# A change to a kernel

A Trainium2 kernel in raw Bass. Each change is traced through the code before it is run; then its result is given, and at the end why.

## The inputs

From the reference program:

~~~python
kernel_name = 'mk_gnn_preln_d2_gnn_r32_623a99'
~~~

The reference program's inputs, by name, type and shape:

~~~text
x: float32 [3125, 64]
src: int32 [103125]
dst: int32 [103125]
edge_attr_64: float32 [103125, 64]
edge_weight: float32 [103125]
L0_gnn_We1: float32 [192, 64]
L0_gnn_be1: float32 [64]
L0_gnn_We2: float32 [64, 64]
L0_gnn_be2: float32 [64]
L0_gnn_We3: float32 [64, 64]
L0_gnn_be3: float32 [64]
L0_gnn_Wn1: float32 [128, 64]
L0_gnn_bn1: float32 [64]
L0_gnn_Wn2: float32 [64, 64]
L0_gnn_bn2: float32 [64]
L0_gnn_Wn3: float32 [64, 64]
L0_gnn_bn3: float32 [64]
L1_gnn_var_u: float32 [64, 8]
L1_gnn_var_c: float32 [8]
L1_gnn_var_w: float32 [8, 64, 64]
L1_gnn_var_b: float32 [64]
~~~

## The kernel

This version passes the check below. Parts that the changes do not touch are left out, as marked.

~~~python
from contextlib import ExitStack
import concourse.bass as bass
from concourse import mybir
F32 = mybir.dt.float32
I32 = mybir.dt.int32
BF16 = mybir.dt.bfloat16
ALU = mybir.AluOpType
ACT = mybir.ActivationFunctionType
AX_X = mybir.AxisListType.X
N = 3125
E = 103125
D = 64
M = 8
P = 125
NB = N // P
NT = E // P
TG = 3
NG = NT // TG
GE = TG * P
PAIRS = NG // 2
TRASH = N
ROWS = N + P
IC = 75
NIC = NT // IC
DC = D + 1
ZC = M * D
RB = 4
TURNS = NG // RB
WG = 64
WT = 16
CB = 4
NCH = -(-NB // CB)
CW = CB * P
EPS = 1e-5
ROUND = 1.5 * 2.0 ** 23
PARTS = 3
TW = 256
def chunk_blocks(c):
    return range(c * CB, min(NB, c * CB + CB))
def chunk_cols(c):
    return c * CW, min(N, c * CW + CW)
def build_gnn(nc, a, out):
    tA = nc.dram_tensor("table_src", (N, D), F32, kind="Internal").ap()
    tB = nc.dram_tensor("table_dst", (N, D), F32, kind="Internal").ap()
    tU = nc.dram_tensor("table_logit_src", (N, M), F32, kind="Internal").ap()
    tV = nc.dram_tensor("table_logit_dst", (N, M), F32, kind="Internal").ap()
    tZ = nc.dram_tensor("table_value_dst", (N * M, D), F32, kind="Internal").ap()
    tLo = nc.dram_tensor("sources_mod_p", (E,), BF16, kind="Internal").ap()
    tZrow = tZ.rearrange("(n m) f -> n (m f)", m=M)
    sum0 = [nc.dram_tensor(f"sum0_{q}", (ROWS, DC), F32, kind="Internal").ap() for q in range(TG)]
    sum1 = [nc.dram_tensor(f"sum1_{q}", (ROWS, D), F32, kind="Internal").ap() for q in range(TG)]
    with ExitStack() as ctx:
        def sb(name, shape, dt=F32):
            return ctx.enter_context(nc.sbuf_tensor(name, shape, dt))
        def sem(name):
            return ctx.enter_context(nc.semaphore(name))
        pair = [ctx.enter_context(nc.psum_tensor(f"banks{k}", [128, 1024], F32)) for k in range(4)]
        bank = [pair[k // 2][:, k % 2 * 512:(k % 2 + 1) * 512] for k in range(8)]
# ... lines 59 to 110 left out
        X = sb("X", [128, RB, TG, 2 * D])
        Y = sb("Y", [P, 2, TG, D])
        XT = sb("XT", [128, RB, GE])
        H1 = sb("H1", [DC, RB, GE])
        H2 = sb("H2", [P, RB, TG, DC])
        KB = sb("KB", [P, RB, GE], I32)
        S = sb("S", [P, RB, TG, P])
        SL = sb("SL", [P, 2, TG, P])
        dd = sb("dd", [P, 4, TG])
        C = sb("C", [P, 2, TG, DC])
        C1 = sb("C1", [P, RB, TG, D])
        slot_s = sb("slot_s", [P, RB, TG], I32)
        slot_d = sb("slot_d", [P, 2, TG], I32)
        slot_c = sb("slot_c", [P, RB, TG], I32)
        U = sb("U", [P, RB, TG, M])
        V = sb("V", [P, 2, TG, M])
        Z = sb("Z", [P, 2, TG, ZC])
        zero = Z[:].rearrange("p j q f -> p (j q f)")[:, 0:(NB + 1) * DC].rearrange("p (b f) -> p b f", f=DC)
        KBT = sb("KBT", [WG, RB, GE], I32)
        OT = sb("OT", [WG, RB, GE])
        BW = sb("BW", [WG, RB, D])
        VW = sb("VW", [WG, RB, M])
        L = sb("L", [P, RB, TG, M])
        EX = sb("EX", [P, RB, TG, M])
# ... lines 135 to 137 left out
        LOB = abf[:, 0:RB * GE // 2].bitcast(BF16).rearrange("p (j e) -> p j e", j=RB)
        TM = abf[:, RB * GE // 2:RB * GE // 2 + TG * NB * M].rearrange("p (q h m) -> p q h m", q=TG, m=M)
# ... lines 140 to 147 left out
        OLT = H2[:].rearrange("p j q f -> p (j q f)")[:, 0:RB * GE // 2].bitcast(BF16).rearrange(
            "p (j e) -> p j e", j=RB)
        HM = r8[:]
        flat = Z[:].rearrange("p j q f -> p (j q f)")
        at_oe, at_oh, at_end = RB * TG * WT * M, RB * TG * (WT * M + WG), RB * TG * (WT * M + WG + WT)
        Q = flat[:, 0:at_oe].rearrange("p (j q n m) -> p j q n m", j=RB, q=TG, m=M)
        OE = flat[:, at_oe:at_oh].rearrange("p (j q n) -> p j q n", j=RB, q=TG)
        OH = flat[:, at_oh:at_end].rearrange("p (j q n) -> p j q n", j=RB, q=TG)
        ZW = X[:, :, :, 0:D]
        R = XT
# ... lines 158 to 192 left out
        lo_load = [sem(f"lo_load{j}") for j in range(RB)]
        u_HM, u_log, u_max, u_sum, u_rec, u_scale, u_head, u_OH = (
            sem(f"u_{n}") for n in ("HM", "log", "max", "sum", "rec", "scale", "head", "OH"))
        u_OLT, u_cand, u_TM, u_sel = sem("u_OLT"), sem("u_cand"), sem("u_TM"), sem("u_sel")
        u_OT, u_V, u_S, u_L, u_EX, u_Q, u_R, u_RS, u_C, u_CS = (
            sem(f"u_{n}") for n in ("OT", "V", "S", "L", "EX", "Q", "R", "RS", "C", "CS"))
        slots_ready = [sem(f"slots_ready{l}") for l in range(2)]
# ... lines 200 to 210 left out
            def __init__(self):
                self.n, self.at = 0, {}
            def add(self, *names):
                for name in names:
                    self.n += 1
                    self.at[name] = self.n
        dv, ac, pe_ = Steps(), Steps(), Steps()
        dv.add("rawf", "hi1", "hi2", "hi3", "lo", "ones0", "ones2", "onesH1", "onesH2", "neg_u", "pads", "padd", "w_ex")
        for k in range(6):
            dv.add(("turned", k), ("turned_f", k))
        dv.add("sh1", "sh2", "sh3")
        dv.add("mean", "xc", "sq", "var", "rstd", "norm", "relu")
        for c in range(NCH):
            dv.add(("ab", c))
        for c in range(NCH):
            dv.add(("agg", c))
        for c in range(NCH):
            dv.add(("x1", c))
        dv.add("mean'", "xc'", "sq'", "var'", "rstd'", "norm'", "relu'")
        for b in range(NB):
            dv.add(("z", b), ("u", b))
        dv.add("u1", "r1", "u2", "r2", "u3", "y01", "y012", "yx", "y")
        ac.add("std")
        for c in range(NCH):
            ac.add(("hT", c))
        for c in range(NCH):
            ac.add(("g1", c))
        for c in range(NCH):
            ac.add(("g2", c))
        ac.add("std'")
        for c in range(NCH):
            ac.add(("h'T", c))
        for k in range(6):
            pe_.add(("turn", k))
        for c in range(NCH):
            pe_.add(("hT", c))
        for c in range(NCH):
            pe_.add(("ab", c))
        for s in ("agg", "g1", "g2", "x1"):
            for c in range(NCH):
                pe_.add((s, c))
        for c in range(NCH):
            pe_.add(("h'T", c))
        for b in range(NB):
            pe_.add(("z", b))
        def done_dve(eng, name):
            eng.wait_ge(dve_step, dv.at[name])
        def done_act(eng, name):
            eng.wait_ge(act_step, ac.at[name])
        def done_pe(eng, name):
            eng.wait_ge(pe_step, pe_.at[name])
        DEPTH = 4
        def over_groups(eng, body):
            for s in range(2 * RB):
                body(s // RB, s % RB)
            with eng.Fori(2, TURNS) as t:
                for j in range(RB):
                    body(t, j)
            for s in range(TURNS * RB, NG + DEPTH):
                body(s // RB, s % RB)
        def back(step, t, j, k):
            jk = (j - k) % RB
            tk = t + (j - k - jk) // RB
            if not isinstance(t, int) or 0 <= RB * tk + jk < NG:
                step(tk, jk)
        def done(eng, counter, t, j, k=0):
            g = RB * t + j - k
            if not isinstance(t, int) or g >= 0:
                eng.wait_ge(counter, g + 1)
        def load_flag(eng):
            eng.wait_ge(flag_ready, 1)
            return eng.value_load(flag_i[0:1, 0:1], min_val=0, max_val=1)
        edge_in = a["edge_attr_64"]
        nodes = "(b p) f -> p b f"
        VAT = 256
        WIN_SPAN = 20
        WL = 19
        block = ctx.enter_context(nc.Block())
        @block.sync
        def _(sp):
            sp.dma_start(rawi[:, 0], a["src"].rearrange("(c q p) -> q c p", q=IC, p=P)).then_inc(idx_in, 16)
            sp.dma_start(rawi[:, 1], a["dst"].rearrange("(c q p) -> q c p", q=IC, p=P)).then_inc(idx_in, 16)
            sp.dma_start(raw[:, 2], a["edge_weight"].rearrange("(c q p) -> q c p", q=IC, p=P)).then_inc(idx_in, 16)
            sp.dma_start(x[:], a["x"].rearrange(nodes, p=P)).then_inc(x_in, 16)
            We1 = a["L0_gnn_We1"]
            loads = [
                (w_ex[0:D, :], We1[0:D, :]),
                (w_ab[0:D, 0:D], We1[D:2 * D, :]),
                (w_ab[0:D, D:2 * D], We1[2 * D:3 * D, :]),
                (w_ab[D:DC, 0:D], a["L0_gnn_be1"].unsqueeze(0)),
                (w2[0:D, :], a["L0_gnn_We2"]), (w2[D:DC, :], a["L0_gnn_be2"].unsqueeze(0)),
                (w3[0:D, :], a["L0_gnn_We3"]), (w3[D:DC, :], a["L0_gnn_be3"].unsqueeze(0)),
                (wn1h[0:D, :], a["L0_gnn_Wn1"][0:D, :]), (wn1h[D:DC, :], a["L0_gnn_bn1"].unsqueeze(0)),
                (wn1a[:], a["L0_gnn_Wn1"][D:2 * D, :]),
                (wn2[0:D, :], a["L0_gnn_Wn2"]), (wn2[D:DC, :], a["L0_gnn_bn2"].unsqueeze(0)),
                (wn3[0:D, :], a["L0_gnn_Wn3"]), (wn3[D:DC, :], a["L0_gnn_bn3"].unsqueeze(0)),
                (w_z[:], a["L1_gnn_var_w"].rearrange("m c d -> c m d")),
                (w_u[0:D, M:2 * M], a["L1_gnn_var_u"]), (w_u[D:DC, M:2 * M], a["L1_gnn_var_c"].unsqueeze(0)),
                (vb[:], a["L1_gnn_var_b"].partition_broadcast(P)),
            ]
            sp.wait_ge(pool_memset, 1)
            for dst, src in loads:
                sp.dma_start(dst, src).then_inc(weights_in, 16)
            for q in range(TG):
                sp.dma_start(sum0[q].rearrange(nodes, p=P), zero).then_inc(zero_out, 16)
                sp.dma_start(sum1[q].rearrange(nodes, p=P), zero[:, :, 0:D]).then_inc(zero_out, 16)
            done_dve(sp, "lo")
            sp.dma_start(tLo.rearrange("(c q p) -> q c p", q=IC, p=P), lo_bf).then_inc(lo_out, 16)
            done_dve(sp, ("ab", NCH - 1))
            sp.dma_start(tA.rearrange(nodes, p=P), ab[:, :, 0:D]).then_inc(table_out, 16)
            sp.dma_start(tB.rearrange(nodes, p=P), ab[:, :, D:2 * D]).then_inc(table_out, 16)
            flag_ = load_flag(sp)
            with sp.If(flag_):
                def rows0w(t, j):
                    g = RB * t + j
                    done(sp, f_T, t, j, RB)
                    sp.dma_start(X[0:P, j, :, 0:D], edge_in[bass.ds(g * GE, GE), :].rearrange("(q p) f -> p q f", p=P)
                                 ).then_inc(x_load[j], 16)
                    done(sp, f_OT, t, j, RB)
                    sp.sem_inc(sp_go, 1)
                    sp.dma_start(KBT[:, j, :], a["dst"][bass.ds(g * GE, GE)].partition_broadcast(WG)
                                 ).then_inc(kbt_load[0][j], 16)
                    done(sp, f_h1, t, j, RB)
# ... lines 334 to 339 left out
                def rows0(i, j):
                    g = 2 * i + j
                    sp.wait_ge(pe_g[0], g * PE0 + P0_T)
                    sp.wait_ge(dve_g[0], g * DVE0 + D0_S)
                    sp.dma_start(X[0:P, j, :, 0:D], edge_in[bass.ds(g * GE, GE), :].rearrange("(q p) f -> p q f", p=P)
                                 ).then_inc(rows_in[0][j], 16)
                    sp.dma_start(KB[:, j, :], a["dst"][bass.ds(g * GE, GE)].partition_broadcast(P)
                                 ).then_inc(rows_in[0][j], 16)
# ... lines 348 to 362 left out
                def rows1w(t, j):
                    g = RB * t + j
                    done(sp, u_V, t, j, RB)
                    sp.sem_inc(sp_go, 1)
                    first = sp.value_load(base_gi[0:1, bass.ds(g, 1)], min_val=0, max_val=N - WG)
                    sp.dma_start(VW[:, j, :], tV[bass.ds(first, WG), :]).then_inc(bw_load[j], 16)
                    done(sp, u_C, t, j, RB)
                    sp.sem_inc(sp_go, 1)
                    for q in range(TG):
                        first = sp.value_load(base_ti[0:1, bass.ds(g * TG + q, 1)], min_val=0, max_val=N - WT)
                        sp.dma_start(ZW[:, j, q, :], tZ[bass.ds(first * M, WT * M), :]).then_inc(zw_load[j], 16)
# ... lines 374 to 378 left out
                def rows1(i, j):
                    g = 2 * i + j
                    sp.wait_ge(dve_g[1], g * DVE1 + D1_S)
                    sp.dma_start(KB[:, j, :], a["src"][bass.ds(g * GE, GE)].partition_broadcast(P)
                                 ).then_inc(rows_in[1][j], 16)
                with sp.Fori(0, PAIRS) as i:
                    rows1(i, 0)
                    rows1(i, 1)
                rows1(PAIRS, 0)
            for q in range(TG):
                sp.wait_ge(scat[1][q], 16 * NG)
            for q in range(TG):
                sp.dma_start(sm[:, q, :, 0:D], sum1[q][0:N, :].rearrange(nodes, p=P)).then_inc(sums1_in, 16)
            done_dve(sp, "y")
            sp.dma_start(out.rearrange(nodes, p=P), h[:]).then_inc(y_out, 16)
            sp.wait_ge(y_out, 16)
        @block.gpsimd
        def _(pool):
            pool.memset(w_ab[:], 0.0)
            pool.memset(w_u[:], 0.0)
            pool.memset(zero, 0.0).then_inc(pool_memset, 1)
            pool.memset(ident[:], 0.0).then_inc(const_ready, 1)
            pool.wait_ge(const_ready, 1)
            pool.affine_select(out=ident[:], in_=ident[:], compare_op=ALU.not_equal, fill=1.0, base=0,
                               pattern=[[-1, 128]], channel_multiplier=1).then_inc(const_ready, 1)
            pool.wait_ge(const_ready, 2)
            pool.memset(tri[:], 1.0).then_inc(const_ready, 1)
            pool.wait_ge(const_ready, 3)
            pool.affine_select(out=tri[:], in_=tri[:], compare_op=ALU.is_gt, fill=0.0, base=0,
                               pattern=[[-1, P]], channel_multiplier=1).then_inc(const_ready, 1)
            pool.iota(trash[:], [[0, 1]], base=TRASH, channel_multiplier=1,
                      allow_small_or_imprecise_dtypes=True).then_inc(const_ready, 1)
            pool.iota(part[:], [[0, 1]], base=0, channel_multiplier=1,
                      allow_small_or_imprecise_dtypes=True).then_inc(const_ready, 1)
            pool.iota(iota_g[:], [[1, WG]], base=0, channel_multiplier=0,
                      allow_small_or_imprecise_dtypes=True).then_inc(const_ready, 1)
            def gathers0w(t, j):
                done(pool, slots_ready[0], t, j)
                pool.sem_inc(pool_go, 1)
                for q in range(TG):
                    pool.indirect_dma_start(X[0:P, j, q, D:2 * D], None, tA,
                                            bass.IndirectOffsetOnAxis(ap=slot_s[:, j, q:q + 1], axis=0)
                                            ).then_inc(gat_a[0][j][q], 16)
            def scatters1w(t, j):
                done(pool, u_CS, t, j)
                for q in range(TG):
                    pool.wait_ge(scat[1][q], 16 * (RB * t + j))
                    pool.sem_inc(retired[1], 1)
                    pool.indirect_dma_start(sum1[q], bass.IndirectOffsetOnAxis(ap=slot_c[:, j, q:q + 1], axis=0),
                                            C1[:, j, q, :], None, compute_op=ALU.add).then_inc(scat[1][q], 16)
            def body1w(t, j):
                back(scatters1w, t, j, 4)
            def gathers(l, i, j):
                g = 2 * i + j
                pool.wait_ge(slots_ready[l], g + 1)
                pool.sem_inc(pool_go, 1)
                for q in range(TG):
                    to_a = X[0:P, j, q, D:2 * D] if l == 0 else U[:, j, q, :]
                    to_b = Y[:, j, q, :] if l == 0 else Z[:, j, q, :]
                    pool.indirect_dma_start(to_a, None, tA if l == 0 else tU,
                                            bass.IndirectOffsetOnAxis(ap=slot_s[:, j, q:q + 1], axis=0)
                                            ).then_inc(gat_a[l][j][q], 16)
                    pool.indirect_dma_start(to_b, None, tB if l == 0 else tZrow,
                                            bass.IndirectOffsetOnAxis(ap=slot_d[:, j, q:q + 1], axis=0)
                                            ).then_inc(gat_b[l][j][q], 16)
                    if l == 1:
                        pool.indirect_dma_start(V[:, j, q, :], None, tV,
                                                bass.IndirectOffsetOnAxis(ap=slot_d[:, j, q:q + 1], axis=0)
                                                ).then_inc(gat_v[j][q], 16)
            def scatters(l, i, j):
                g = 2 * i + j
                for q in range(TG):
                    pool.wait_ge(scat[l][q], 16 * g)
                    pool.sem_inc(retired[l], 1)
                pool.wait_ge(dve_g[l], g * (DVE0, DVE1)[l] + (D0_C, D1_C)[l] + 2 * (DVE0, DVE1)[l])
                pool.sem_inc(pool_go, 1)
                for q in range(TG):
                    pool.indirect_dma_start((sum0, sum1)[l][q],
                                            bass.IndirectOffsetOnAxis(ap=slot_c[:, j, q:q + 1], axis=0),
                                            (C, C1)[l][:, j, q, :], None, compute_op=ALU.add
                                            ).then_inc(scat[l][q], 16)
            for l in range(2):
                if l == 0:
                    pool.wait_ge(table_out, 32)
                    pool.wait_ge(zero_out, 16 * 2 * TG)
                else:
                    pool.wait_ge(table_out, 64)
                    pool.wait_ge(z_out[0], 16 * (NB - NB // 2))
                    pool.wait_ge(z_out[1], 16 * (NB // 2))
                flag_ = load_flag(pool)
                with pool.If(flag_):
                    if l == 0:
                        over_groups(pool, lambda t, j: back(gathers0w, t, j, 0))
                    else:
                        over_groups(pool, body1w)
                with pool.Else():
                    gathers(l, 0, 0)
                    with pool.Fori(0, PAIRS) as i:
                        gathers(l, i, 1)
                        scatters(l, i, 0)
# ... lines 479 to 482 left out
        def _(act):
            def norm_std(name, var):
                done_dve(act, var)
                act.activation(st[:, 2], st[:, 1], ACT.Sqrt, bias=eps_col[:, 0:1], scale=1.0 / D).then_inc(act_step, 1)
            def slots(l, i, j):
                g = 2 * i + j
                act.copy(slot_s[:, j, :], src_i[:, bass.ds(g * TG, TG)])
                act.copy(slot_d[:, j, :], dst_i[:, bass.ds(g * TG, TG)]).then_inc(slots_ready[l], 1)
            norm_std("std", "var")
            for c in range(NCH):
                lo, hi = chunk_cols(c)
                done_pe(act, ("hT", c))
                act.copy(hT[0:D, lo:hi], bank[c % 2][0:D, 0:hi - lo]).then_inc(act_step, 1)
            def group0(i, j):
                g = 2 * i + j
                act.wait_ge(pe_g[0], (g + 2) * PE0 + P0_T)
                act.copy(XT[:, j, :], bank[j % 2][:, 0:GE]).then_inc(act_g[0], 1)
                slots(0, i + 1, j)
                act.wait_ge(pe_g[0], (g + 2) * PE0 + P0_H1)
                act.activation(H1[0:D, j, :], bank[2 + j % 2][0:D, 0:GE], ACT.Relu).then_inc(act_g[0], 1)
                act.wait_ge(pe_g[0], (g + 2) * PE0 + P0_H2)
                act.activation(H2[:, j, :, 0:D], bank[4 + j % 2][0:P, 0:TG * D].rearrange("p (q f) -> p q f", q=TG),
                               ACT.Relu).then_inc(act_g[0], 1)
# ... lines 506 to 509 left out
            def slots_w(l, t, j):
                act.copy(slot_s[:, j, :], src_i[:, bass.ds((RB * t + j) * TG, TG)]).then_inc(slots_ready[l], 1)
            def turned_w(t, j):
                done(act, f_T, t, j)
                done(act, f_h1, t, j, RB)
                act.copy(XT[:, j, :], bank[j % 2][:, 0:GE]).then_inc(f_XT, 1)
                slots_w(0, t + 1, j)
            def hidden1_w(t, j):
                done(act, f_h1, t, j)
                done(act, f_h2, t, j, RB)
                act.activation(H1[0:D, j, :], bank[2 + j % 2][0:D, 0:GE], ACT.Relu).then_inc(f_H1, 1)
            def hidden2_w(t, j):
                done(act, f_h2, t, j)
                done(act, f_seg, t, j, RB)
                act.activation(H2[:, j, :, 0:D], bank[4 + j % 2][0:P, 0:TG * D].rearrange("p (q f) -> p q f", q=TG),
                               ACT.Relu).then_inc(f_H2, 1)
            def sources0_w(t, j):
                done(act, f_SL, t, j, RB)
                act.dma_start(KB[:, j, :], a["src"][bass.ds((RB * t + j) * GE, GE)].partition_broadcast(P)
                              ).then_inc(kb_load[0][j], 16)
            def body0w(t, j):
                back(sources0_w, t, j, -2)
                back(turned_w, t, j, 0)
                back(hidden1_w, t, j, 1)
                back(hidden2_w, t, j, 2)
            flag_ = load_flag(act)
            with act.If(flag_):
                for j in range(RB):
                    slots_w(0, 0, j)
                sources0_w(0, 0)
                sources0_w(0, 1)
                over_groups(act, body0w)
            with act.Else():
                slots(0, 0, 0)
                slots(0, 0, 1)
                with act.Fori(0, PAIRS) as i:
                    group0(i, 0)
                    group0(i, 1)
                group0(PAIRS, 0)
                for c in range(NCH):
                    lo, hi = chunk_cols(c)
                    act.wait_ge(sum_pe, c + 1)
                    act.copy(sT[:, lo:hi], bank[c % 2][0:DC, 0:hi - lo]).then_inc(sum_act, 1)
                act.wait_ge(sum_act, NCH)
                act.sem_inc(sT_ready, 1)
            for s, to in (("g1", hT), ("g2", nT2)):
                for c in range(NCH):
                    lo, hi = chunk_cols(c)
                    done_pe(act, (s, c))
                    act.activation(to[0:D, lo:hi], bank[c % 2][0:D, 0:hi - lo], ACT.Relu).then_inc(act_step, 1)
            norm_std("std'", "var'")
            for c in range(NCH):
                lo, hi = chunk_cols(c)
                done_pe(act, ("h'T", c))
                act.copy(hT[0:D, lo:hi], bank[c % 2][0:D, 0:hi - lo]).then_inc(act_step, 1)
            def group1(i, j):
                g = 2 * i + j
                act.wait_ge(dve_g[1], (g + 2) * DVE1 + D1_SUB)
                act.activation(EX[:, j], L[:, j], ACT.Exp).then_inc(act_g[1], 1)
                act.wait_ge(pe_g[1], (g + 2) * PE1 + P1_C)
                slots(1, i + 1, j)
            def exps_w(t, j):
                done(act, u_L, t, j)
                done(act, u_Q, t, j, RB)
                act.activation(EX[:, j], L[:, j], ACT.Exp).then_inc(u_EX, 1)
            def reduced_w(t, j):
                done(act, u_R, t, j)
                done(act, u_C, t, j, RB)
                act.copy(R[:, j, :], bank[2 + j % 2][:, 0:GE]).then_inc(u_RS, 1)
            def combined_w(t, j):
                g = RB * t + j
                done(act, u_C, t, j)
                act.wait_ge(retired[1], TG * g)
                act.copy(slot_c[:, j, :], slot_all[:, bass.ds(g * TG, TG)])
                act.copy(C1[:, j], bank[4 + j % 2][0:P, 0:TG * D].rearrange("p (q f) -> p q f", q=TG)).then_inc(u_CS, 1)
            def rows1_w(t, j):
                at = bass.ds((RB * t + j) * GE, GE)
                done(act, u_OT, t, j, RB)
                act.dma_start(KBT[:, j, :], a["dst"][at].partition_broadcast(WG)).then_inc(kbt_load[1][j], 16)
                done(act, u_S, t, j, RB)
                act.dma_start(KB[:, j, :], a["src"][at].partition_broadcast(P)).then_inc(kb_load[1][j], 16)
                done(act, u_OLT, t, j, RB)
                act.dma_start(LOB[:, j, :], tLo[at].partition_broadcast(P)).then_inc(lo_load[j], 16)
            def body1w(t, j):
                back(rows1_w, t, j, -2)
                back(reduced_w, t, j, 2)
                back(combined_w, t, j, 3)
                back(exps_w, t, j, 1)
            flag_ = load_flag(act)
            with act.If(flag_):
                act.wait_ge(f_dd, 1)
                act.wait_ge(lo_out, 16)
                done_dve(act, "u3")
                rows1_w(0, 0)
                rows1_w(0, 1)
                over_groups(act, body1w)
            with act.Else():
                slots(1, 0, 0)
                slots(1, 0, 1)
                with act.Fori(0, PAIRS) as i:
                    group1(i, 0)
                    group1(i, 1)
                group1(PAIRS, 0)
        @block.vector
        def _(dve):
            def step(ins):
                ins.then_inc(dve_step, 1)
            windows = [0]
            def win(ins):
                windows[0] += 1
                ins.then_inc(win_dve, 1)
                dve.wait_ge(win_dve, windows[0])
            def layer_norm(t):
                step(dve.tensor_reduce(st[:, 0], x[:], AX_X, ALU.add))
                done_dve(dve, "mean" + t)
                step(dve.scalar_tensor_tensor(out=h[:], in0=st[:, 0].unsqueeze(2).to_broadcast([P, NB, D]),
                                              scalar=-1.0 / D, in1=x[:], op0=ALU.mult, op1=ALU.add))
                done_dve(dve, "xc" + t)
                step(dve.tensor_tensor(sq, h[:], h[:], ALU.mult))
                done_dve(dve, "sq" + t)
                step(dve.tensor_reduce(st[:, 1], sq, AX_X, ALU.add))
                done_act(dve, "std" + t)
                step(dve.reciprocal(st[:, 3], st[:, 2]))
                done_dve(dve, "rstd" + t)
                step(dve.tensor_tensor(h[:], h[:], st[:, 3].unsqueeze(2).to_broadcast([P, NB, D]), ALU.mult))
                done_dve(dve, "norm" + t)
                step(dve.tensor_scalar(h[:], h[:], 0.0, None, ALU.max))
            dve.memset(eps_col[:], EPS)
            win(dve.memset(ones[:], 1.0))
            win(dve.memset(sT[:], 0.0))
            dve.wait_ge(idx_in, 48)
            step(dve.tensor_copy(raw[:, 0:2], rawi))
            def blocks_of(to, from_, names):
                step(dve.tensor_scalar(to, from_, 1.0 / P, -(P - 1) / 2.0 / P, ALU.mult, ALU.add))
                done_dve(dve, names[0])
                step(dve.tensor_scalar(to, to, ROUND, None, ALU.add))
                done_dve(dve, names[1])
                step(dve.tensor_scalar(to, to, -ROUND, None, ALU.add))
                done_dve(dve, names[2])
# ... lines 649 to 733 left out
            def group0(i, j):
                g = 2 * i + j
                base = (g + 2) * DVE0
                equal_rows(0, i, j, dst_f)
                for q in range(TG):
                    dve.wait_ge(gat_a[0][j][q], (i + 1) * 16)
                    dve.wait_ge(gat_b[0][j][q], (i + 1) * 16)
                dve.tensor_tensor(X[0:P, j, :, D:2 * D], X[0:P, j, :, D:2 * D], Y[:, j], ALU.add).then_inc(dve_g[0], 1)
                dve.wait_ge(pe_g[0], (g + 2) * PE0 + P0_C)
                dve.tensor_copy(C[:, j], bank[6 + j % 2][0:P, 0:TG * DC].rearrange("p (q f) -> p q f", q=TG)
                                ).then_inc(dve_g[0], 1)
            def window_t(t, j):
                dve.wait_ge(kbt_load[0][j], (t + 1) * 16)
                done(dve, f_h1, t, j, RB)
                dve.tensor_scalar(OT[:, j, :], KBT[:, j, :], base_p[0:WG, bass.ds(RB * t + j, 1)], None,
                                  ALU.is_equal).then_inc(f_OT, 1)
            def window_e(t, j):
                done(dve, f_seg, t, j, RB)
                dve.tensor_tensor(OE[:, j], iota_g[:].unsqueeze(1).to_broadcast([P, TG, WG]),
                                  rel_g[:, bass.ds((RB * t + j) * TG, TG)].unsqueeze(2).to_broadcast([P, TG, WG]),
                                  ALU.is_equal).then_inc(f_OE, 1)
            def add_window(t, j):
                done(dve, f_seg, t, j)
                done(dve, f_acc, t, j, 1)
                first = dve.value_load(base_gi[0:1, bass.ds(RB * t + j, 1)], min_val=0, max_val=N - WG)
                to = sT[:, bass.ds(first, WG)]
                dve.tensor_tensor(to, to, bank[6 + j % 2][0:DC, 0:WG], ALU.add).then_inc(f_acc, 1)
            def same_before(t, j):
                g = RB * t + j
                dve.wait_ge(kb_load[0][j], (t + 1) * 16)
                done(dve, f_cnt, t, j, 2)
                for q in range(TG):
                    last = dve.scalar_tensor_tensor(out=SL[:, j % 2, q, :], in0=KB[:, j, q * P:(q + 1) * P],
                                                    scalar=src_f[:, bass.ds(g * TG + q, 1)], in1=tri[:],
                                                    op0=ALU.is_equal, op1=ALU.mult)
                last.then_inc(f_SL, 1)
            def count_before(t, j):
                g = RB * t + j
                done(dve, f_SL, t, j)
                dve.tensor_reduce(counts[:, bass.ds(g * TG, TG)], SL[:, j % 2], AX_X, ALU.add).then_inc(f_cnt, 1)
            def body0w(t, j):
                back(window_t, t, j, 0)
                back(same_before, t, j, 1)
                back(window_e, t, j, 2)
                back(count_before, t, j, 1)
                back(add_window, t, j, 3)
# ... lines 780 to 818 left out
            def group1(i, j):
# ... lines 820 to 846 left out
                dve.wait_ge(pe_g[1], (g + 2) * PE1 + P1_C)
                dve.tensor_copy(C1[:, j], bank[6 + j % 2][0:P, 0:TG * D].rearrange("p (q f) -> p q f", q=TG)
                                ).then_inc(s, 1)
            done_dve(dve, ("u", NB - 1))
            of_u = urow[:].rearrange("p b m -> p (b m)")
            step(dve.tensor_copy(u_parts[:, 0, :], of_u))
            done_dve(dve, "u1")
            step(dve.tensor_tensor(u_rest, of_u, u_parts[:, 0, :], ALU.subtract))
            done_dve(dve, "r1")
            step(dve.tensor_copy(u_parts[:, 1, :], u_rest))
            done_dve(dve, "u2")
            step(dve.tensor_tensor(u_rest, u_rest, u_parts[:, 1, :], ALU.subtract))
            done_dve(dve, "r2")
            step(dve.tensor_copy(u_parts[:, 2, :], u_rest))
            def window1_t(t, j):
                dve.wait_ge(kbt_load[1][j], (t + 1) * 16)
                done(dve, u_V, t, j, RB)
                dve.tensor_scalar(OT[:, j, :], KBT[:, j, :], base_p[0:WG, bass.ds(RB * t + j, 1)], None,
                                  ALU.is_equal).then_inc(u_OT, 1)
            def sources_t(t, j):
                dve.wait_ge(lo_load[j], (t + 1) * 16)
                done(dve, u_cand, t, j, RB)
                dve.tensor_scalar(OLT[:, j, :], LOB[:, j, :], part[:, 0:1], None, ALU.is_equal).then_inc(u_OLT, 1)
            def block_mask(t, j):
                done(dve, u_TM, t, j, 1)
                dve.tensor_tensor(HM, iota_g[:, 0:NB].unsqueeze(1).to_broadcast([P, TG, NB]),
                                  src_hi[:, bass.ds((RB * t + j) * TG, TG)].unsqueeze(2).to_broadcast([P, TG, NB]),
                                  ALU.is_equal).then_inc(u_HM, 1)
            def choose(t, j):
                done(dve, u_HM, t, j)
                done(dve, u_cand, t, j)
                done(dve, u_sel, t, j, 1)
                cand = pair[3 * (j % 2)][0:P, 0:TG * TW].rearrange("p (q n) -> p q n", q=TG)[:, :, 0:NB * M]
                dve.tensor_tensor(TM, cand.rearrange("p q (h m) -> p q h m", m=M),
                                  HM.unsqueeze(3).to_broadcast([P, TG, NB, M]), ALU.mult).then_inc(u_TM, 1)
            def source_logits(t, j):
                done(dve, u_TM, t, j)
                dve.tensor_reduce(U[:, j], TM.rearrange("p q h m -> p q m h"), AX_X, ALU.add).then_inc(u_sel, 1)
            def same_source(t, j):
                kf = src_f[:, bass.ds((RB * t + j) * TG, TG)]
                dve.wait_ge(kb_load[1][j], (t + 1) * 16)
                done(dve, u_R, t, j, RB)
                dve.tensor_tensor(S[:, j], KB[:, j, :].rearrange("p (q f) -> p q f", q=TG),
                                  kf.unsqueeze(2).to_broadcast([P, TG, P]), ALU.is_equal).then_inc(u_S, 1)
            def logits(t, j):
                done(dve, u_sel, t, j)
                done(dve, u_V, t, j)
                done(dve, u_EX, t, j, RB)
                dve.tensor_tensor(L[:, j], U[:, j], bank[4 + j % 2][0:P, VAT:VAT + TG * M].rearrange(
                    "p (q m) -> p q m", q=TG), ALU.add).then_inc(u_log, 1)
            def logits_max(t, j):
                done(dve, u_log, t, j)
                dve.tensor_reduce(r4[:, 0], L[:, j], AX_X, ALU.max).then_inc(u_max, 1)
            def logits_less_max(t, j):
                done(dve, u_max, t, j)
                dve.tensor_tensor(L[:, j], L[:, j], r4[:, 0].unsqueeze(2).to_broadcast([P, TG, M]),
                                  ALU.subtract).then_inc(u_L, 1)
            def exp_sums(t, j):
                done(dve, u_EX, t, j)
                dve.tensor_reduce(r4[:, 1], EX[:, j], AX_X, ALU.add).then_inc(u_sum, 1)
            def edge_weights(t, j):
                done(dve, u_sum, t, j)
                dve.reciprocal(r4[:, 2], r4[:, 1]).then_inc(u_rec, 1)
            def edge_scales(t, j):
                done(dve, u_rec, t, j)
                dve.tensor_tensor(r4[:, 3], r4[:, 2], wgt[:, bass.ds((RB * t + j) * TG, TG)],
                                  ALU.mult).then_inc(u_scale, 1)
            def head_weights(t, j):
                done(dve, u_scale, t, j)
                dve.tensor_tensor(EX[:, j], EX[:, j], r4[:, 3].unsqueeze(2).to_broadcast([P, TG, M]),
                                  ALU.mult).then_inc(u_head, 1)
            def tile_window(t, j):
                done(dve, u_Q, t, j, RB)
                dve.tensor_tensor(OH[:, j], iota_g[:, 0:WT].unsqueeze(1).to_broadcast([P, TG, WT]),
                                  rel_t[:, bass.ds((RB * t + j) * TG, TG)].unsqueeze(2).to_broadcast([P, TG, WT]),
                                  ALU.is_equal).then_inc(u_OH, 1)
            def window_weights(t, j):
                done(dve, u_head, t, j)
                done(dve, u_OH, t, j)
                done(dve, u_R, t, j, RB)
                dve.tensor_tensor(Q[:, j], OH[:, j].unsqueeze(3).to_broadcast([P, TG, WT, M]),
                                  EX[:, j].unsqueeze(2).to_broadcast([P, TG, WT, M]), ALU.mult).then_inc(u_Q, 1)
            def body1w(t, j):
                back(exp_sums, t, j, 2)
                back(block_mask, t, j, 1)
                back(edge_weights, t, j, 2)
                back(choose, t, j, 1)
                back(edge_scales, t, j, 2)
                back(source_logits, t, j, 1)
                back(head_weights, t, j, 2)
                back(tile_window, t, j, 2)
                back(logits, t, j, 1)
                back(window_weights, t, j, 2)
                back(logits_max, t, j, 1)
                back(same_source, t, j, 1)
                back(logits_less_max, t, j, 1)
                back(window1_t, t, j, 0)
                back(sources_t, t, j, 0)
            flag_ = load_flag(dve)
            with dve.If(flag_):
                over_groups(dve, body1w)
            with dve.Else():
                with dve.Fori(0, PAIRS) as i:
                    group1(i, 0)
                    group1(i, 1)
                group1(PAIRS, 0)
            dve.wait_ge(sums1_in, 16 * TG)
            step(dve.tensor_tensor(h[:], sm[:, 0, :, 0:D], sm[:, 1, :, 0:D], ALU.add))
            done_dve(dve, "y01")
            step(dve.tensor_tensor(h[:], h[:], sm[:, 2, :, 0:D], ALU.add))
            done_dve(dve, "y012")
            step(dve.tensor_tensor(h[:], h[:], vb[:].unsqueeze(1).to_broadcast([P, NB, D]), ALU.add))
            done_dve(dve, "yx")
            step(dve.tensor_tensor(h[:], h[:], x[:], ALU.add))
        @block.tensor
        def _(pe):
            def turn_nodes(name, from_, width, act_name):
                for c in range(NCH):
                    if c >= 2:
                        done_act(pe, (act_name, c - 2))
                    for n, b in enumerate(chunk_blocks(c)):
                        last = pe.transpose(bank[c % 2][0:width, n * P:(n + 1) * P], from_(b), ident[0:P, 0:P])
                    last.then_inc(pe_step, 1)
            pe.wait_ge(const_ready, 2)
            done_dve(pe, "rawf")
            for k in range(6):
                what, half = k // 2, k % 2
                for n, c in enumerate(range(0, 6) if half == 0 else range(6, NIC)):
                    last = pe.transpose(bank[2 + k][0:P, n * IC:(n + 1) * IC], raw[:, what, c, :], ident[0:IC, 0:IC])
                last.then_inc(pe_step, 1)
            done_dve(pe, ("turned_f", 5))
            pe.wait_ge(win_dve, 1)
            for k in range(2):
                lo, hi = (0, 6 * IC) if k == 0 else (6 * IC, NT)
                pe.matmul(bank[2 + k][0:P, 0:hi - lo], ones[:], dst_f[0:1, lo:hi], start=True, stop=True
                          ).then_inc(win_pe, 1)
            pe.wait_ge(win_dve, WIN_SPAN)
            pe.transpose(bank[4][0:1, 0:P], span[:, 0:1], ident[0:P, 0:P]).then_inc(win_pe, 1)
            done_dve(pe, "relu")
            turn_nodes("hT", lambda b: h[:, b, :], D, "hT")
            done_act(pe, ("hT", NCH - 1))
# ... lines 988 to 1016 left out
            def turn_w(t, j):
                pe.wait_ge(x_load[j], (t + 1) * 16)
                for q in range(TG):
                    pe.wait_ge(gat_a[0][j][q], (t + 1) * 16)
                done(pe, f_XT, t, j, 2)
                for q in range(TG):
                    last = pe.transpose(bank[j % 2][:, q * P:(q + 1) * P], X[0:P, j, q, :], ident[0:P, 0:P])
                last.then_inc(f_T, 1)
            def layer1_w(t, j):
                done(pe, f_OT, t, j)
                pe.wait_ge(bw_load[j], (t + 1) * 16)
                done(pe, f_XT, t, j)
                done(pe, f_H1, t, j, 2)
                pe.matmul(bank[2 + j % 2][0:D, 0:GE], w_ex[:], XT[:, j, :], start=True, stop=False)
                pe.matmul(bank[2 + j % 2][0:D, 0:GE], BW[:, j, :], OT[:, j, :], start=False, stop=True
                          ).then_inc(f_h1, 1)
            def layer2_w(t, j):
                done(pe, f_H1, t, j)
                done(pe, f_H2, t, j, 2)
                for q in range(TG):
                    last = pe.matmul(bank[4 + j % 2][0:P, q * D:(q + 1) * D], H1[:, j, q * P:(q + 1) * P], w2[:],
                                     start=True, stop=True)
                last.then_inc(f_h2, 1)
            def segment_w(t, j):
                done(pe, f_H2, t, j)
                done(pe, f_OE, t, j)
                done(pe, f_acc, t, j, 2)
                for q in range(TG):
                    last = pe.matmul(bank[6 + j % 2][0:DC, 0:WG], H2[:, j, q, :], OE[:, j, q, :],
                                     start=(q == 0), stop=(q == TG - 1))
                last.then_inc(f_seg, 1)
            def body0w(t, j):
                back(turn_w, t, j, 0)
                back(layer1_w, t, j, 1)
                back(layer2_w, t, j, 2)
                back(segment_w, t, j, 3)
# ... lines 1053 to 1071 left out
                    done_dve(pe, ("agg", c - 2))
                pe.matmul(bank[2 + c % 2][0:D, 0:hi - lo], w3[:], sT[:, lo:hi], start=True, stop=True
                          ).then_inc(pe_step, 1)
            done_dve(pe, ("agg", NCH - 1))
            for c in range(NCH):
                lo, hi = chunk_cols(c)
                if c >= 2:
                    done_act(pe, ("g1", c - 2))
                pe.matmul(bank[c % 2][0:D, 0:hi - lo], wn1h[:], hT[:, lo:hi], start=True, stop=False)
                pe.matmul(bank[c % 2][0:D, 0:hi - lo], wn1a[:], nT2[0:D, lo:hi], start=False, stop=True
                          ).then_inc(pe_step, 1)
            done_act(pe, ("g1", NCH - 1))
            for c in range(NCH):
                lo, hi = chunk_cols(c)
                if c >= 2:
                    done_act(pe, ("g2", c - 2))
                pe.matmul(bank[c % 2][0:D, 0:hi - lo], wn2[:], hT[:, lo:hi], start=True, stop=True
                          ).then_inc(pe_step, 1)
            done_act(pe, ("g2", NCH - 1))
            for c in range(NCH):
                if c >= 2:
                    done_dve(pe, ("x1", c - 2))
                for n, b in enumerate(chunk_blocks(c)):
                    last = pe.matmul(bank[4 + c % 2][0:P, n * D:(n + 1) * D], nT2[:, b * P:(b + 1) * P], wn3[:],
                                     start=True, stop=True)
                last.then_inc(pe_step, 1)
            done_dve(pe, "relu'")
            turn_nodes("h'T", lambda b: h[:, b, :], D, "h'T")
            done_act(pe, ("h'T", NCH - 1))
            for b in range(NB):
                if b >= 2:
                    done_dve(pe, ("u", b - 2))
                pe.matmul(bank[2 * (b % 2)][0:P, :], hT[0:D, b * P:(b + 1) * P],
                          w_z[:].rearrange("c m d -> c (m d)"), start=True, stop=True)
                pe.matmul(bank[2 * (b % 2) + 1][0:P, 0:2 * M], hT[:, b * P:(b + 1) * P], w_u[:],
                          start=True, stop=True).then_inc(pe_step, 1)
            done_dve(pe, ("u", NB - 1))
            def group1(i, j):
                g = 2 * i + j
                pe.wait_ge(dve_g[1], (g + 2) * DVE1 + D1_Z)
                for q in range(TG):
                    for m in range(M):
                        last = pe.matmul(bank[6 + j % 2][0:P, q * D:(q + 1) * D], S[:, j, q, :],
                                         Z[:, j, q, m * D:(m + 1) * D], start=(m == 0), stop=(m == M - 1))
                last.then_inc(pe_g[1], 1)
            def logits_w(t, j):
                done(pe, u_OT, t, j)
                pe.wait_ge(bw_load[j], (NG - j + RB - 1) // RB * 16 + (t + 1) * 16)
                done(pe, u_log, t, j, 2)
                for q in range(TG):
                    last = pe.matmul(bank[4 + j % 2][0:P, VAT + q * M:VAT + (q + 1) * M],
                                     OT[:, j, q * P:(q + 1) * P], VW[:, j, :], start=True, stop=True)
                last.then_inc(u_V, 1)
            def candidates_w(t, j):
                done(pe, u_OLT, t, j)
                done(pe, u_TM, t, j, 2)
                for q in range(TG):
                    for k in range(PARTS):
                        last = pe.matmul(pair[3 * (j % 2)][0:P, q * TW:q * TW + NB * M],
                                         OLT[:, j, q * P:(q + 1) * P], u_parts[:, k, :],
                                         start=(k == 0), stop=(k == PARTS - 1))
                last.then_inc(u_cand, 1)
            def reduce_w(t, j):
                done(pe, u_Q, t, j)
                done(pe, u_S, t, j)
                done(pe, u_RS, t, j, 2)
                for q in range(TG):
                    last = pe.matmul(bank[2 + j % 2][:, q * P:(q + 1) * P], Q[:, j, q].rearrange("p n m -> p (n m)"),
                                     S[:, j, q, :], start=True, stop=True)
                last.then_inc(u_R, 1)
            def combine_w(t, j):
                done(pe, u_RS, t, j)
                pe.wait_ge(zw_load[j], (t + 1) * 16 * TG)
                done(pe, u_CS, t, j, 2)
                for q in range(TG):
                    last = pe.matmul(bank[4 + j % 2][0:P, q * D:(q + 1) * D], R[:, j, q * P:(q + 1) * P],
                                     ZW[:, j, q, :], start=True, stop=True)
                last.then_inc(u_C, 1)
            def body1w(t, j):
                back(reduce_w, t, j, 2)
                back(combine_w, t, j, 3)
                back(candidates_w, t, j, 0)
                back(logits_w, t, j, 0)
            flag_ = load_flag(pe)
            with pe.If(flag_):
                done_dve(pe, "u3")
                over_groups(pe, body1w)
            with pe.Else():
                with pe.Fori(0, PAIRS) as i:
                    group1(i, 0)
                    group1(i, 1)
                group1(PAIRS, 0)
NAMES = ["x", "src", "dst", "edge_attr_64", "edge_weight", "L0_gnn_We1", "L0_gnn_be1", "L0_gnn_We2", "L0_gnn_be2",
         "L0_gnn_We3", "L0_gnn_be3", "L0_gnn_Wn1", "L0_gnn_bn1", "L0_gnn_Wn2", "L0_gnn_bn2", "L0_gnn_Wn3",
         "L0_gnn_bn3", "L1_gnn_var_u", "L1_gnn_var_c", "L1_gnn_var_w", "L1_gnn_var_b"]
def kernel(**inputs):
    import numpy as _np
    import concourse.bacc as _bacc
    from concourse import mybir as _mybir
    from concourse.bass_utils import run_bass_kernel_spmd as _run
    nc = _bacc.Bacc("TRN2", target_bir_lowering=False, num_devices=1)
    arrays, aps = {}, {}
    for name in NAMES:
        v = _np.ascontiguousarray(inputs[name])
        arrays[f"in_{name}"] = v
        aps[name] = nc.dram_tensor(f"in_{name}", v.shape, _mybir.dt.from_np(v.dtype), kind="ExternalInput").ap()
    out = nc.dram_tensor("out_0", (N, D), _mybir.dt.float32, kind="ExternalOutput").ap()
    build_gnn(nc, aps, out)
    r = _run(nc, [arrays], core_ids=[0])
    return r.results[0]["out_0"]
~~~

## The check

Each version is built for the chip and then run in the instruction-level simulator with its race detector on. The run must end, and the outputs must be finite and agree with the reference within bounds. A version can fail by a data race, a semaphore race, a deadlock, NaN or inf, wrong values, a read of memory that it has not written, or a refusal by the build. The simulator fills memory that was never written with NaN and refuses most reads of bytes that still belong to an earlier tile.

## Change 1, to the kernel above

~~~diff
--- before.py
+++ after.py
@@ -259,7 +259,7 @@
             eng.wait_ge(act_step, ac.at[name])
         def done_pe(eng, name):
             eng.wait_ge(pe_step, pe_.at[name])
-        DEPTH = 4
+        DEPTH = 6
         def over_groups(eng, body):
             for s in range(2 * RB):
                 body(s // RB, s % RB)
@@ -282,7 +282,6 @@
             return eng.value_load(flag_i[0:1, 0:1], min_val=0, max_val=1)
         edge_in = a["edge_attr_64"]
         nodes = "(b p) f -> p b f"
-        VAT = 256
         WIN_SPAN = 20
         WL = 19
         block = ctx.enter_context(nc.Block())
@@ -427,7 +426,7 @@
                     pool.indirect_dma_start(sum1[q], bass.IndirectOffsetOnAxis(ap=slot_c[:, j, q:q + 1], axis=0),
                                             C1[:, j, q, :], None, compute_op=ALU.add).then_inc(scat[1][q], 16)
             def body1w(t, j):
-                back(scatters1w, t, j, 4)
+                back(scatters1w, t, j, 5)
             def gathers(l, i, j):
                 g = 2 * i + j
                 pool.wait_ge(slots_ready[l], g + 1)
@@ -581,7 +580,7 @@
                 done(act, u_C, t, j)
                 act.wait_ge(retired[1], TG * g)
                 act.copy(slot_c[:, j, :], slot_all[:, bass.ds(g * TG, TG)])
-                act.copy(C1[:, j], bank[4 + j % 2][0:P, 0:TG * D].rearrange("p (q f) -> p q f", q=TG)).then_inc(u_CS, 1)
+                act.copy(C1[:, j], bank[5][0:P, 0:TG * D].rearrange("p (q f) -> p q f", q=TG)).then_inc(u_CS, 1)
             def rows1_w(t, j):
                 at = bass.ds((RB * t + j) * GE, GE)
                 done(act, u_OT, t, j, RB)
@@ -592,8 +591,8 @@
                 act.dma_start(LOB[:, j, :], tLo[at].partition_broadcast(P)).then_inc(lo_load[j], 16)
             def body1w(t, j):
                 back(rows1_w, t, j, -2)
-                back(reduced_w, t, j, 2)
-                back(combined_w, t, j, 3)
+                back(reduced_w, t, j, 4)
+                back(combined_w, t, j, 5)
                 back(exps_w, t, j, 1)
             flag_ = load_flag(act)
             with act.If(flag_):
@@ -892,7 +891,7 @@
                 done(dve, u_sel, t, j)
                 done(dve, u_V, t, j)
                 done(dve, u_EX, t, j, RB)
-                dve.tensor_tensor(L[:, j], U[:, j], bank[4 + j % 2][0:P, VAT:VAT + TG * M].rearrange(
+                dve.tensor_tensor(L[:, j], U[:, j], bank[4][0:P, 0:TG * M].rearrange(
                     "p (q m) -> p q m", q=TG), ALU.add).then_inc(u_log, 1)
             def logits_max(t, j):
                 done(dve, u_log, t, j)
@@ -927,16 +926,16 @@
                 dve.tensor_tensor(Q[:, j], OH[:, j].unsqueeze(3).to_broadcast([P, TG, WT, M]),
                                   EX[:, j].unsqueeze(2).to_broadcast([P, TG, WT, M]), ALU.mult).then_inc(u_Q, 1)
             def body1w(t, j):
-                back(exp_sums, t, j, 2)
+                back(exp_sums, t, j, 3)
                 back(block_mask, t, j, 1)
-                back(edge_weights, t, j, 2)
+                back(edge_weights, t, j, 3)
                 back(choose, t, j, 1)
-                back(edge_scales, t, j, 2)
+                back(edge_scales, t, j, 3)
                 back(source_logits, t, j, 1)
-                back(head_weights, t, j, 2)
-                back(tile_window, t, j, 2)
+                back(head_weights, t, j, 3)
+                back(tile_window, t, j, 3)
                 back(logits, t, j, 1)
-                back(window_weights, t, j, 2)
+                back(window_weights, t, j, 3)
                 back(logits_max, t, j, 1)
                 back(same_source, t, j, 1)
                 back(logits_less_max, t, j, 1)
@@ -1117,9 +1116,9 @@
             def logits_w(t, j):
                 done(pe, u_OT, t, j)
                 pe.wait_ge(bw_load[j], (NG - j + RB - 1) // RB * 16 + (t + 1) * 16)
-                done(pe, u_log, t, j, 2)
-                for q in range(TG):
-                    last = pe.matmul(bank[4 + j % 2][0:P, VAT + q * M:VAT + (q + 1) * M],
+                done(pe, u_log, t, j, 1)
+                for q in range(TG):
+                    last = pe.matmul(bank[4][0:P, q * M:(q + 1) * M],
                                      OT[:, j, q * P:(q + 1) * P], VW[:, j, :], start=True, stop=True)
                 last.then_inc(u_V, 1)
             def candidates_w(t, j):
@@ -1142,14 +1141,14 @@
             def combine_w(t, j):
                 done(pe, u_RS, t, j)
                 pe.wait_ge(zw_load[j], (t + 1) * 16 * TG)
-                done(pe, u_CS, t, j, 2)
-                for q in range(TG):
-                    last = pe.matmul(bank[4 + j % 2][0:P, q * D:(q + 1) * D], R[:, j, q * P:(q + 1) * P],
+                done(pe, u_CS, t, j, 1)
+                for q in range(TG):
+                    last = pe.matmul(bank[5][0:P, q * D:(q + 1) * D], R[:, j, q * P:(q + 1) * P],
                                      ZW[:, j, q, :], start=True, stop=True)
                 last.then_inc(u_C, 1)
             def body1w(t, j):
-                back(reduce_w, t, j, 2)
-                back(combine_w, t, j, 3)
+                back(reduce_w, t, j, 4)
+                back(combine_w, t, j, 5)
                 back(candidates_w, t, j, 0)
                 back(logits_w, t, j, 0)
             flag_ = load_flag(pe)
~~~

### Trace

1. The hunks, in order.
- `DEPTH` goes from 4 to 6, so `over_groups` unrolls two more tail slots.
- `VAT` is removed.
- Pool: `scatters1w` moves from lag 4 to lag 5.
- ACT: `combined_w` reads `bank[5]`. `reduced_w` moves from lag 2 to 4, and `combined_w` from 3 to 5.
- DVE: `logits` reads `bank[4]` columns 0:24. The six-step chain from `exp_sums` to `window_weights` moves from lag 2 to 3.
- PE: `logits_w` writes `bank[4]` columns 0:24 and waits for `u_log` at lag 1. `combine_w` writes `bank[5]` columns 0:192 and waits for `u_CS` at lag 1. `reduce_w` moves to lag 4, `combine_w` to 5.

2. Does the loop reach every group? NG = 275, TURNS = 68, and the unrolled tail is s = 272 to 280. Group 274 at lag 5 falls at s = 279. At s = 280, lag 5 gives 275, and `0 <= RB * tk + jk < NG` drops it. Lag 5 at t = 2, j = 0 gives jk = 3 and tk = t + (0-5-3)//4 = t-2, which is group 3. At j = 1 it gives jk = 0, tk = t-1, group 4. The previous slot, s = 7, handled group 2 through the Python path, so no group is skipped or doubled. The counts stay positive: `combine_w` on group 3 waits `u_CS` >= 3 and `zw_load[3]` >= 48; `reduce_w` on group 4 waits `u_RS` >= 3. Layer 0 gets empty extra slots, since its printed bodies go through `back`.

3. Is `VAT` still used? Both printed uses, in `logits` and `logits_w`, are rewritten. The parts left out do not show another, and no claim rests on them.

4. Who touches bank 4? `logits_w(g)` writes [0:125, 0:24] after `done(pe, u_log, t, j, 1)`, meaning u_log >= g: the read of group g-1 has completed. `logits(g)` reads after `done(dve, u_V, t, j)`, u_V >= g+1. For g = 0 the PE wait drops out; g = 1 waits 1; g = 274 waits 274. The last earlier users are the `x1` chunks, and PE passed `done_dve(pe, "relu'")` after them. Three matmuls with `start=True` and `stop=True` fill disjoint columns; clearing bits does not clear data, as the Trainium skill's PSUM page says, so their finished results stand. One bank holds 512 fp32 and 24 are used.

5. Who touches bank 5? `combine_w(g)` waits u_CS >= g, and `combined_w(g)` waits u_C >= g+1. The `u_CS` increment sits on the `C1` copy, the instruction that reads the bank, not on the `slot_c` copy before it. With `pair[3 * (j % 2)]`, candidates use banks 0,1 or 6,7, and reductions use 2 and 3. No other window step of layer 1 touches 4 or 5, so PE and DVE meet only in bank 4 and PE and ACT only in bank 5 among these two, each ordered both ways.

6. Does the longer lag outlive a ring of four?
- `Q[j]`: `window_weights(g)` waits u_R for g-4.
- `S[j]`: `same_source(g)` waits u_R for g-4.
- `R[j]`: `reduced_w(g)` waits u_C for g-4.
- `ZW[j]`: SP waits u_C for g-4.
- `EX[j]`: `exps_w(g)` waits u_Q for g-4.
- `OH[j]`: `tile_window(g)` waits u_Q for g-4.
- `C1[j]` and `slot_c[j]`: `combined_w(g)` waits `retired[1]` >= 3g. Pool raises that only after `scat[1][q]` >= 16(g-1), so scatters up to g-2 have landed and g-4 is free.
The single `r4` columns keep their order within the chain: each step waits for the previous step's semaphore, and `exp_sums` of the next group follows `head_weights` and `window_weights` of this one. `window_weights` waits for `u_head`, which completes the read of `r4[:, 3]`.

7. With rings protected by waits, could the lag deadlock? Slot s on each engine:
- PE: reduce(s-4), combine(s-5), candidates(s), logits_w(s).
- ACT: rows1(s+2), reduced(s-4), combined(s-5), exps(s-1).
- DVE: the weight chain (s-3) interleaved with logits (s-1), then window1_t(s) and sources_t(s).
PE slot s needs u_Q(s-4), from DVE slot s-1; u_RS(s-5) and u_CS(s-6), from ACT slot s-1; u_OLT(s), u_OT(s) and u_log(s-1), all from DVE slot s. DVE slot s needs u_V(s-1) and u_cand(s-1), PE slot s-1; u_EX(s-3), ACT slot s-2; u_R(s-5) for `same_source(s-1)`, PE slot s-1; u_R(s-7) for Q; and loads issued by rows1(s) at ACT slot s-2. It needs nothing from PE or ACT slot s. ACT slot s needs u_R(s-4) and u_C(s-5), the first two PE steps of slot s, then u_L(s-1), DVE slot s; rows1(s+2) needs u_S(s-2), from DVE slot s-1. No arrow returns.

8. The tightest case is SP. `rows1w(g)` waits u_V(g-4), loads VW(g), waits u_C(g-4), loads ZW(g), then goes to g+1. So VW(s) is behind u_C(s-5). Does `logits_w(s)` stall on a combine that PE has not reached? In PE's `body1w`, `back(combine_w, t, j, 5)` precedes `back(logits_w, t, j, 0)`, so combine(s-5) is issued first in the same slot. By hand at s = 5: VW(5) follows ZW(4), which needs u_C >= 1. PE slot 5 runs reduce(1), then combine(0), needing u_RS >= 1 from ACT slot 4 and ZW(0), loaded with no wait. Then logits_w(5) gets its window. At s = 100 it is combine(95). In the tail no window past 274 is wanted. One more lag would have closed a cycle; lag 5 does not. The loop call in SP's left-out lines changes only when SP starts a group, as its order follows the groups.

9. Pool and the end. `scatters1w(g)` waits u_CS >= g+1, and `combined_w(g)` needs only Pool's group g-1 to have passed its waits. No cycle arises. SP's final wait of 16·275 per `scat[1][q]` is met by 275 scatters each, and each new wait count has one producing instruction stream.

10. Forecast: no fault found. The riskiest access is the single-buffered `bank[5]`, closed by `done(pe, u_CS, t, j, 1)` against the increment on the `C1` copy. The riskiest order is SP's u_C wait, closed by combine standing ahead of logits_w in PE's body. What remains uncertain is the omitted code.

Verdict before the run: it passes the check (chance of passing: 90 in 100).

### Result

The version passed the check.

## Why change 1 passed

A near version failed with a data race:

~~~text
PsumBankConflict: PSUM bank conflict (core 0): DVE READ(banks2) and the earlier PE WRITE(banks2) both use PSUM bank 4, partitions 0-31, and nothing orders them: the earlier instruction is PE instruction #3308 and engine DVE is only synchronized with PE instructions through #3302.
Prior Instruction I-6270 :  PE Matmult out=[dt.float32@banks2_set+128:[[1024, 125], [1, 64]]] in=[dt.float32@X_set+256:[[1536, 128], [1, 64]], dt.float32@XT_set+250:[[1500, 128], [1, 125]]] start_tensor_calc=True stop_tensor_calc=True tile_size=(128, 128) tile_position=(0, 0)  update:S[u_C]++1
[cut]
~~~

From that version to this one:

~~~diff
--- before.py
+++ after.py
@@ -283,5 +283,4 @@
         edge_in = a["edge_attr_64"]
         nodes = "(b p) f -> p b f"
-        VAT = 256
         WIN_SPAN = 20
         WL = 19
@@ -582,5 +581,5 @@
                 act.wait_ge(retired[1], TG * g)
                 act.copy(slot_c[:, j, :], slot_all[:, bass.ds(g * TG, TG)])
-                act.copy(C1[:, j], bank[4 + j % 2][0:P, 0:TG * D].rearrange("p (q f) -> p q f", q=TG)).then_inc(u_CS, 1)
+                act.copy(C1[:, j], bank[5][0:P, 0:TG * D].rearrange("p (q f) -> p q f", q=TG)).then_inc(u_CS, 1)
             def rows1_w(t, j):
                 at = bass.ds((RB * t + j) * GE, GE)
@@ -893,5 +892,5 @@
                 done(dve, u_V, t, j)
                 done(dve, u_EX, t, j, RB)
-                dve.tensor_tensor(L[:, j], U[:, j], bank[4 + j % 2][0:P, VAT:VAT + TG * M].rearrange(
+                dve.tensor_tensor(L[:, j], U[:, j], bank[4][0:P, 0:TG * M].rearrange(
                     "p (q m) -> p q m", q=TG), ALU.add).then_inc(u_log, 1)
             def logits_max(t, j):
@@ -1118,7 +1117,7 @@
                 done(pe, u_OT, t, j)
                 pe.wait_ge(bw_load[j], (NG - j + RB - 1) // RB * 16 + (t + 1) * 16)
-                done(pe, u_log, t, j, 2)
-                for q in range(TG):
-                    last = pe.matmul(bank[4 + j % 2][0:P, VAT + q * M:VAT + (q + 1) * M],
+                done(pe, u_log, t, j, 1)
+                for q in range(TG):
+                    last = pe.matmul(bank[4][0:P, q * M:(q + 1) * M],
                                      OT[:, j, q * P:(q + 1) * P], VW[:, j, :], start=True, stop=True)
                 last.then_inc(u_V, 1)
@@ -1143,7 +1142,7 @@
                 done(pe, u_RS, t, j)
                 pe.wait_ge(zw_load[j], (t + 1) * 16 * TG)
-                done(pe, u_CS, t, j, 2)
-                for q in range(TG):
-                    last = pe.matmul(bank[4 + j % 2][0:P, q * D:(q + 1) * D], R[:, j, q * P:(q + 1) * P],
+                done(pe, u_CS, t, j, 1)
+                for q in range(TG):
+                    last = pe.matmul(bank[5][0:P, q * D:(q + 1) * D], R[:, j, q * P:(q + 1) * P],
                                      ZW[:, j, q, :], start=True, stop=True)
                 last.then_inc(u_C, 1)
~~~

The easiest place to break is PSUM banks 4 and 5, which `combine_w` and the logits shared by parity as `bank[4 + j % 2]`.

In slot s of the near version, PE runs group s-5 of `combine_w` while DVE runs group s-1 of `logits`: same parity, same bank, though columns 0:192 and 256:280 are disjoint. `logits` waits for its own `u_V`, raised a PE slot earlier, so nothing orders the two.

The message shows this write: `banks2_set+128` with `update:S[u_C]++1` is `combine_w` at q = 2, j = 0, in bank 4. The DVE read is `logits`, the only DVE step of the window loop that reads bank 4 or 5, likely four groups later; the printed part of the message does not name it.

In the starting kernel the same parity met, but `reduce_w` at lag 2 waited for `u_Q` of group s-2, and `window_weights` stands after `logits` in DVE's body. The new lags make that `u_Q` one of slot s-1, before the read.

This version gives logits `bank[4]` and combine `bank[5]`. `done(pe, u_log, t, j, 1)` and `done(pe, u_CS, t, j, 1)` guard the single copies.

The deciding rule is in the message and on the Trainium skill's PSUM page: two engines on one bank and quadrant collide even at disjoint columns.

On a chip. No chip run of this version is shown, and a pass in the simulator leaves that open.

The trace in hindsight. The forecast was right. Steps 4 and 5 decided it: each bank has one reader and one writer, ordered both ways, with `u_log` and `u_CS` at lag 1 giving waits of g for group g. Recounted, 275 groups, tail slots 272 to 280, 24 and 192 columns all hold. The trace did not name the ordering through `u_Q` that the new lags removed, which is why combine and the logits needed separate banks or a wait of their own. Step 8's remark on SP's loop call rested on left-out lines; the pass settles in the simulator that no deadlock follows, as steps 7 and 8 argued.

To carry over. When a software pipeline's lags change, list the pairs in one PSUM bank that were ordered only through another step's semaphore, and check that each is still ordered, or now has its own wait or its own bank; disjoint columns do not help.
